# A change to a kernel

A Trainium2 kernel in raw Bass. Each change is traced through the code before it is run; then its result is given, and at the end why.

## The inputs

From the reference program:

~~~python
kernel_name = 'mk_recurrent_d2_jaxref_r8_f5b4fe'
~~~

The reference program's inputs, by name, type and shape:

~~~text
L0_attn_hidden_states: float32 [8, 256, 256]
L0_attn_Wq: float32 [3072, 256]
L0_attn_Wk: float32 [3072, 256]
L0_attn_Wv: float32 [2048, 256]
L0_attn_Wo: float32 [256, 2048]
L0_ffn_wq_gate: int32 [704, 256]
L0_ffn_s_gate: float32 [704]
L0_ffn_wq_up: int32 [704, 256]
L0_ffn_s_up: float32 [704]
L0_ffn_wq_down: int32 [256, 704]
L0_ffn_s_down: float32 [256]
L1_attn_w_qkv: float32 [768, 256]
L1_attn_q_norm_w: float32 [16]
L1_attn_k_norm_w: float32 [16]
L1_attn_w_proj: float32 [256, 256]
L1_attn_b_proj: float32 [256]
L1_ffn_router_w: float32 [8, 256]
L1_ffn_gate_w: float32 [8, 256, 176]
L1_ffn_up_w: float32 [8, 256, 176]
L1_ffn_down_w: float32 [8, 176, 256]
L1_ffn_s_gate_w: float32 [256, 352]
L1_ffn_s_gate_b: float32 [352]
L1_ffn_s_up_w: float32 [256, 352]
L1_ffn_s_up_b: float32 [352]
L1_ffn_s_down_w: float32 [352, 256]
L1_ffn_s_down_b: float32 [256]
~~~

## The kernel

This version passes the check below. Parts that the changes do not touch are left out, as marked.

~~~python
from contextlib import ExitStack
import math
import concourse.bass as bass
from concourse import mybir
F32 = mybir.dt.float32
F32R = mybir.dt.float32r
I32 = mybir.dt.int32
ALU = mybir.AluOpType
ACT = mybir.ActivationFunctionType
AX = mybir.AxisListType
P = 128
D = 256
KC = D // P
NTOK, SEQ, BATCH = 2048, 256, 8
NT = NTOK // P
STEP = 512
NSTEP = NTOK // STEP
TT = STEP // P
# ... lines 19 to 21 left out
HALF = DR // 2
# ... lines 23 to 36 left out
TB = SEQ // P
# ... lines 38 to 40 left out
NCHUNK, CHUNK = 10, 512
# ... lines 42 to 49 left out
class Names:
# ... lines 51 to 54 left out
    def ps(self, name, shape=(P, 512)):
        return self.ctx.enter_context(self.nc.psum_tensor(self.prefix + name, list(shape), F32))
# ... lines 57 to 68 left out
class Shared0:
    def __init__(self, nc, ctx):
        n = Names(nc, ctx, "s0_")
        self.tab = n.sb("tab", [P, 4, SEQ])
        self.xs = n.sb("xs", [P, 2, 2, KC, STEP], F32R)
class Shared1:
    def __init__(self, nc, ctx, sh):
        n = Names(nc, ctx, "s1_")
        self.w = sh.wh[:, 0:6 * D * KC].rearrange("p (q c n) -> p q c n", q=2, c=KC)
        self.pt = sh.wh[:, 6 * D * KC:W_END].rearrange("p (r q n) -> p r q n", r=2, q=2)
# ... lines 79 to 99 left out
def norm_rows(dve, l1, rows):
    for t in range(TB):
        i = dve.tensor_scalar(l1.xt[:, t, :], rows[:, t, :], l1.mv[:, t, 0:1], l1.tmp[:, t:t + 1], ALU.subtract, ALU.mult)
    return i
def stage_first(nc, a, sh, s0, xn_dram, g_dram, wgu_dram, wd_dram, w1_dram, wp_dram):
# ... lines 105 to 107 left out
    NHID, NRAW, NSPLIT = 3, 4, 3
# ... lines 109 to 117 left out
    with ExitStack() as ctx:
# ... lines 119 to 128 left out
        hid = n.sb("hid", [P, NHID, 2, STEP], F32R)
# ... lines 130 to 133 left out
        T = [n.ps(f"turn{i}") for i in range(KC)]
        G = [n.ps(f"gate{i}") for i in range(2)]
        U = [n.ps(f"up{i}") for i in range(2)]
        Y = [n.ps(f"down{i}") for i in range(2)]
        S = {s: n.sem(s) for s in ("id_in", "own", "consts", "ve_ready", "rs_ready", "xn_ready", "turned", "xs_hi", "xs_lo",
                                   "scale_in", "sd_in", "padded", "w_hi", "w_lo", "d_hi", "d_lo", "nqk_raw", "up_full", "act_ready",
                                   "prod", "hid_hi", "hid_lo", "down_done", "y_ready", "y_act", "y_out",
                                   "const_in", "piece_hi", "piece_lo", "rw_hi", "const_done")}
# ... lines 142 to 149 left out
        def piece(i):
# ... lines 151 to 153 left out
            if kind == "g":
                at = slice(m * CHUNK, (m + 1) * CHUNK)
                return from_, sh.wh[:, at], sh.wl[:, at]
            to = split[:, OUT[i] % NSPLIT, :, 0:cols]
            return from_, to[:, 0], to[:, 1]
        with nc.Block() as block:
# ... lines 160 to 230 left out
            def _(pool):
# ... lines 232 to 237 left out
                for K in range(L):
# ... lines 239 to 241 left out
                    for i in PIECE_AT.get(K, []):
                        raw_, hi, lo = piece(i)
                        pool.wait_ge(S["piece_hi"], i + 1)
                        pool.tensor_tensor(lo, raw_, hi, ALU.subtract).then_inc(S["piece_lo"], 1)
# ... lines 246 to 252 left out
            def _(act):
                def weights_hi(k):
                    for i in range(2):
                        if k == 0:
                            act.wait_ge(w_in[i], 16)
                        act.activation(part(i, w[i][:, 0, :], k), part(i, raw[i][:, :], k), ACT.Copy, bias=-128.0).then_inc(S["w_hi"], 1)
                def down_hi(k):
                    if k == 0:
                        act.wait_ge(w_in[2], 32)
                    act.activation(part(2, w[2][:, 0, :], k), part(2, raw[2][:, :], k), ACT.Copy, bias=-128.0).then_inc(S["d_hi"], 1)
                def xs_hi(si):
# ... lines 264 to 267 left out
                    for c in range(KC):
                        act.wait_ge(S["turned"], KC * si + c + 1)
                        act.activation(xs[:, slot, 0, c, :], T[c][:, :], ACT.Copy).then_inc(S["xs_hi"], 1)
# ... lines 271 to 280 left out
                for K in range(L):
# ... lines 282 to 295 left out
                    if K >= NHID:
                        act.wait_ge(S["down_done"], K - NHID + 1)
                    act.activation(hid[:, K % NHID, 0, :], act_g[:, K % 2, :], ACT.Copy).then_inc(S["hid_hi"], 1)
                    for i in PIECE_AT.get(K, []):
# ... lines 300 to 303 left out
                        act.activation(hi, raw_, ACT.Copy).then_inc(S["piece_hi"], 1)
                    if K == 4:
                        act.wait_ge(S["const_in"], 96)
                        act.activation(sh.rw[:, 0, :, :], rr[:, :, :], ACT.Copy).then_inc(S["rw_hi"], 1)
                y_silu(NSTEP - 1)
            @block.vector
            def _(dve):
# ... lines 311 to 327 left out
                def norm_x(si):
# ... lines 329 to 336 left out
                    for t in range(TT):
                        i = dve.tensor_scalar(xn[:, si % 2, t, :], x[:, tiles + t, :], mv[:, t, 0:1], tmp[:, t:t + 1], ALU.subtract, ALU.mult)
                    i.then_inc(S["xn_ready"], 1)
                def xs_lo(si):
                    slot = STEPS[si] % 2
                    for c in range(KC):
                        dve.wait_ge(S["xs_hi"], KC * si + c + 1)
                        dve.tensor_tensor(xs[:, slot, 1, c, :], T[c][:, :], xs[:, slot, 0, c, :], ALU.subtract).then_inc(S["xs_lo"], 1)
                def low_part(i, k):
                    return dve.scalar_tensor_tensor(out=part(i, w[i][:, 1, :], k), in0=part(i, raw[i][:, :], k), scalar=-128.0,
                                                    in1=part(i, w[i][:, 0, :], k), op0=ALU.add, op1=ALU.subtract)
# ... lines 348 to 374 left out
                for K in range(L):
# ... lines 376 to 395 left out
                    dve.tensor_tensor(hid[:, K % NHID, 1, :], act_g[:, K % 2, :], hid[:, K % NHID, 0, :], ALU.subtract)\
                       .then_inc(S["hid_lo"], 1)
                    if K == 5:
                        dve.wait_ge(S["rw_hi"], 1)
                        dve.tensor_tensor(sh.rw[:, 1, :, :], rr[:, :, :], sh.rw[:, 0, :, :], ALU.subtract).then_inc(S["const_done"], 1)
# ... lines 401 to 403 left out
            def _(pe):
                def turn(si):
# ... lines 406 to 427 left out
                def down(K):
# ... lines 429 to 434 left out
                    for tt in range(TT):
                        o = Y[tt // 2][:, (tt % 2) * D:(tt % 2 + 1) * D]
                        hh, hl = (hid[:, K % NHID, q, tt * P:(tt + 1) * P] for q in range(2))
# ... lines 438 to 443 left out
                turn(0)
                for K in range(L):
                    si, k = divmod(K, HT)
                    up(K)
                    if k == 3 and si + 1 < NSTEP:
                        turn(si + 1)
# ... lines 450 to 453 left out
def stage_attention0(nc, a, sh, s0, l1, xn_dram, g_dram, w1_dram, wp_dram, wgu_dram):
    UN = 2 * HG
    N = NST * UN
    NJ = 4
    NRAW = 4
# ... lines 459 to 466 left out
        before = [(FIRST[u], own)] if 0 <= own < NST else []
        after = []
# ... lines 469 to 477 left out
    JOB = {job: i for i, job in enumerate(ORDER)}
# ... lines 479 to 500 left out
    MERGES = {(d, i): 2 * (d - LAST) + i for d in range(LAST, NST) for i in range(2)}
    NEEDS = {"rk0": C_RK, "rq0": C_RQ, "v0": C_V + 1, "q0": C_QK, "k0": C_QK + 1, "q2": C_QK + 2, "k2": C_QK + 3, "o0": C_O + 1}
    with ExitStack() as ctx:
        n_ = Names(nc, ctx, "a0_")
# ... lines 505 to 513 left out
        pr = n_.sb("pr", [P, 2, 2, SEQ])
        pt = n_.sb("pt", [P, 2, 2, 512], F32R)
        ot = n_.sb("ot", [P, 2, HG, STEP], F32R)
        nb, sm, ri = (n_.sb(s, [P, 2, 2]) for s in ("nb", "sm", "ri"))
        PJ = [n_.ps(f"job{i}") for i in range(NJ)]
        PS = [n_.ps(f"score{i}") for i in range(2)]
        PT = n_.ps("turn")
        PO = n_.ps("out")
# ... lines 522 to 524 left out
        S = {s: n_.sem(s) for s in (
            "w_hi", "w_lo", "job_full", "job_free", "job_hi", "rot_add", "rot_hi", "rot_lo", "score_full",
            "max_ready", "exp_ready", "sum_inv", "norm_ready", "turn_full", "turn_hi", "turn_free", "pv_done", "out_hi",
# ... lines 528 to 539 left out
        with nc.Block() as block:
            @block.sync
            def _(sp):
# ... lines 543 to 552 left out
                def stack_k(d, j):
# ... lines 554 to 556 left out
                    for part, copies in ((0, 2), (1, 1)):
                        for r in range(2):
                            for copy in range(copies):
                                at = HALF * (2 * copy + r)
                                sp.dma_start(sk[at:at + HALF, part, j, :].bitcast(F32),
                                             rot["k"][HALF * j:HALF * (j + 1), 2 * (1 - part) + r, :]).then_inc(kstack_in[j], 16)
                def stack_q(d, j):
# ... lines 564 to 566 left out
                    for part in range(2):
                        for r in range(2):
                            at = HALF * (2 * part + r)
                            sp.dma_start(sq[at:at + HALF, j, :].bitcast(F32),
                                         rot["q"][HALF * j:HALF * (j + 1), 2 * (1 - part) + r, :]).then_inc(qstack_in[j], 16)
                def load_rest(d, i):
# ... lines 573 to 577 left out
                    at = extra(d, i, 0) % NRAW
                    sp.dma_start(raw[:, at, :].rearrange("p (t d) -> p t d", t=2),
                                 a["x"][t * P:(t + 2) * P, :].rearrange("(t p) d -> p t d", p=P)).then_inc(raw_in[at], 16)
                    at += 1
                    sp.dma_start(raw[:, at, :], g_dram[d - LAST, :, i]).then_inc(raw_in[at], 16)
# ... lines 583 to 624 left out
            def _(pool):
                def rotate(d, q, i):
                    r = rot[q]
                    pool.wait_ge(S["job_free"], JOB[(f"r{q}1", d)] + 1)
                    pool.tensor_tensor(r[:, 0, :], r[:, 0, :], r[:, 2, :], ALU.subtract).then_inc(S["rot_add"], 1)
                    pool.tensor_tensor(r[:, 1, :], r[:, 1, :], r[:, 3, :], ALU.add).then_inc(S["rot_add"], 1)
                def rotate_lo(d, q, i):
                    r = rot[q]
                    pool.wait_ge(S["rot_hi"], 2 * d + i + 1)
                    pool.tensor_tensor(r[:, 0:2, :].bitcast(F32R), r[:, 0:2, :], r[:, 2:4, :],
                                       ALU.subtract).then_inc(S["rot_lo"], 1)
                def normalise(n):
                    pool.wait_ge(S["sum_inv"], n + 1)
                    e = pr[:, n % 2]
                    pool.tensor_tensor(e, e, ri[:, n % 2, :].unsqueeze(2).broadcast_to([P, 2, SEQ]), ALU.mult)\
                        .then_inc(S["norm_ready"], 1)
                def merge(d, i):
                    acc = sacc[:, (d - LAST) * TT + 2 * i:(d - LAST) * TT + 2 * i + 2, :]
                    k, at = MERGES[d, i], extra(d, i, 0) % NRAW
                    xg = [raw[:, at + j, :].rearrange("p (t d) -> p t d", t=2) for j in range(2)]
                    for j in range(2):
                        pool.wait_ge(raw_in[at + j], 16 * (extra(d, i, j) // NRAW + 1))
# ... lines 647 to 655 left out
                for st, u in SLOTS:
# ... lines 657 to 663 left out
                    if (st, u) in CHUNK_AT:
                        i = CHUNK_AT[st, u]
                        at = slice(CHUNK * (i % NCHUNK), CHUNK * (i % NCHUNK + 1))
                        pool.wait_ge(S["w_hi"], i + 1)
                        pool.tensor_tensor(wl[:, at], raw[:, i % NRAW, :], wh[:, at], ALU.subtract).then_inc(S["w_lo"], 1)
# ... lines 669 to 674 left out
            def _(act):
                def job_hi(job):
                    name, _ = job
                    if name[0] in "qkv":
                        act.wait_ge(S["job_full"], JOB[job] + 1)
                        act.activation(target(job)[0], PJ[JOB[job] % NJ][:, :], ACT.Copy,
                                       scale=SCALE0 if name[0] == "q" else 1.0).then_inc(S["job_hi"], 1)
                def rot_hi(d, q, i):
                    act.wait_ge(S["rot_add"], 4 * d + 2 * i + 2)
                    act.activation(rot[q][:, 2:4, :].bitcast(F32R), rot[q][:, 0:2, :], ACT.Copy).then_inc(S["rot_hi"], 1)
                def exps(n):
                    act.wait_ge(S["max_ready"], n + 1)
                    if n >= 2:
                        act.wait_ge(S["turn_full"], n - 1)
                    for t in range(2):
                        i = act.activation(pr[:, n % 2, t, :], PS[n % 2][:, t * SEQ:(t + 1) * SEQ], ACT.Exp,
                                           bias=nb[:, n % 2, t:t + 1], accum_out=sm[:, n % 2, t:t + 1])
                    i.then_inc(S["exp_ready"], 1)
                def turn_hi(n):
                    act.wait_ge(S["turn_full"], n + 1)
                    if n >= 2:
                        act.wait_ge(S["pv_done"], n - 1)
                    act.activation(pt[:, n % 2, 0, :], PT[:, :], ACT.Copy).then_inc(S["turn_hi"], 1)
                def out_hi(n):
                    act.wait_ge(S["pv_done"], n + 1)
                    act.activation(ot[:, 0, n // 2 % HG, :], PO[:, :], ACT.Copy).then_inc(S["out_hi"], 1)
                for st, u in SLOTS:
# ... lines 702 to 712 left out
                    if 0 <= n < N:
                        turn_hi(n)
                    for job in second:
                        job_hi(job)
                    if (st, u) in CHUNK_AT:
# ... lines 718 to 720 left out
                        act.activation(wh[:, CHUNK * (i % NCHUNK):CHUNK * (i % NCHUNK + 1)], raw[:, i % NRAW, :], ACT.Copy)\
                           .then_inc(S["w_hi"], 1)
            @block.vector
            def _(dve):
                dve.memset(sk[DR:P, 1, :, :].bitcast(F32), 0.0).then_inc(S["zeroed"], 1)
                def job_out(job):
                    name, d = job
                    bank, i = PJ[JOB[job] % NJ], int(name[-1])
                    if name[0] == "r":
# ... lines 730 to 735 left out
                        for s in range(2):
                            m = dve.tensor_tensor(rot[q][:, 2 * half + s, :].rearrange("p (b n) -> p b n", b=2),
                                                  bank[:, :].rearrange("p (b n) -> p b n", b=2),
                                                  tab[:, 2 * "qk".index(q) + (s if half == 0 else 1 - s), :].unsqueeze(1)
                                                  .broadcast_to([P, 2, SEQ]), ALU.mult)
                        m.then_inc(S["job_free"], 1)
                    elif name[0] == "o":
                        dve.wait_ge(S["job_full"], JOB[job] + 1)
                        at = (d % NSTEP) * TT + 2 * i
                        acc = sacc[:, at:at + 2, :]
# ... lines 746 to 751 left out
                    else:
                        hi, lo = target(job)
                        dve.wait_ge(S["job_hi"], SPLIT[job] + 1)
                        if name[0] == "q":
                            dve.scalar_tensor_tensor(out=lo, in0=bank[:, :], scalar=SCALE0, in1=hi, op0=ALU.mult, op1=ALU.subtract)\
                               .then_inc(S["job_free"], 1)
                        else:
                            dve.tensor_tensor(lo, bank[:, :], hi, ALU.subtract).then_inc(S["job_free"], 1)
# ... lines 760 to 773 left out
                def rotate(d, q, i):
                    r = rot[q]
                    dve.wait_ge(S["job_free"], JOB[(f"r{q}1", d)] + 1)
                    dve.tensor_tensor(r[:, 0, :], r[:, 0, :], r[:, 2, :], ALU.subtract).then_inc(S["rot_add"], 1)
                    dve.tensor_tensor(r[:, 1, :], r[:, 1, :], r[:, 3, :], ALU.add).then_inc(S["rot_add"], 1)
                def rotate_lo(d, q, i):
                    r = rot[q]
                    dve.wait_ge(S["rot_hi"], 2 * d + i + 1)
                    dve.tensor_tensor(r[:, 0:2, :].bitcast(F32R), r[:, 0:2, :], r[:, 2:4, :],
                                       ALU.subtract).then_inc(S["rot_lo"], 1)
                for st, u in SLOTS:
# ... lines 785 to 794 left out
                    if 0 <= n - 2 < N and n % 2 == 1:
                        h = (n - 2) // 2
                        dve.wait_ge(S["out_hi"], h + 1)
                        dve.tensor_tensor(ot[:, 1, h % HG, :], PO[:, :], ot[:, 0, h % HG, :], ALU.subtract).then_inc(S["out_free"], 1)
# ... lines 799 to 803 left out
                    if 0 <= n < N:
                        dve.wait_ge(S["turn_hi"], n + 1)
                        dve.tensor_tensor(pt[:, n % 2, 1, :], PT[:, :], pt[:, n % 2, 0, :], ALU.subtract).then_inc(S["turn_free"], 1)
# ... lines 807 to 813 left out
            def _(pe):
                def do_job(job):
                    name, d = job
                    at = JOB[job]
                    if at >= NJ:
                        pe.wait_ge(S["job_free"], at - NJ + 1)
                    if name in NEEDS and d % NSTEP == 0 and d >= NSTEP:
                        pe.wait_ge(S["w_lo"], chunk_count(d // NSTEP, NEEDS[name]))
                    bank = PJ[at % NJ]
# ... lines 823 to 845 left out
                def scores(n):
# ... lines 847 to 855 left out
                    for t in range(2):
                        out = PS[n % 2][:, t * SEQ:(t + 1) * SEQ]
                        a, z = bb * SEQ + t * P, bb * SEQ
                        product(pe, out, (qn[:, h % 2, 0, a:a + P], qn[:, h % 2, 1, a:a + P]),
                                (kn[:, h % 2, 0, z:z + SEQ], kn[:, h % 2, 1, z:z + SEQ]), True, False)
                        pe.matmul(out, sq[:, h, a:a + P], sk[:, 0, h, z:z + SEQ], start=False, stop=False)
                        i = pe.matmul(out, sq[:, h, a:a + P], sk[:, 1, h, z:z + SEQ], start=False, stop=True)
                    i.then_inc(S["score_full"], 1)
                def turn(n):
                    pe.wait_ge(S["norm_ready"], n + 1)
                    if n >= 1:
                        pe.wait_ge(S["turn_free"], n)
                    for kc in range(2):
                        for t in range(2):
                            i = pe.transpose(PT[:, kc * SEQ + t * P:kc * SEQ + (t + 1) * P], pr[:, n % 2, t, kc * P:(kc + 1) * P],
                                             ident[:, :])
                    i.then_inc(S["turn_full"], 1)
                def values(n):
                    d, h, bb = n // UN, n % UN // 2, n % 2
                    pe.wait_ge(S["turn_free"], n + 1)
                    if bb == 0:
                        if n >= 2:
                            pe.wait_ge(S["out_free"], n // 2)
                        pe.wait_ge(S["job_free"], JOB["v3", d] + 1)
                    for kc in range(2):
                        vv = [v[:, d % 2, s, 2 * bb + kc, h * DV:(h + 1) * DV] for s in range(2)]
                        pp = [pt[:, n % 2, s, kc * SEQ:(kc + 1) * SEQ] for s in range(2)]
                        i = product(pe, PO[:, bb * SEQ:(bb + 1) * SEQ], vv, pp, kc == 0, kc == 1)
                    i.then_inc(S["pv_done"], 1)
                for st, u in SLOTS:
                    n = UN * st + u
                    first, second = slot_jobs(st, u)
                    if 0 <= n + 1 < N:
                        scores(n + 1)
                    for job in first:
                        do_job(job)
                    if 0 <= n < N:
                        turn(n)
                    for job in second:
                        do_job(job)
                    if 0 <= n - 1 < N:
                        values(n - 1)
# ... lines 898 to 904 stand in the diff
    UNIT, SLOT_GOAL, EARLY_GOAL = 10, 30.6, 14
    def attn_jobs(n):
        b, u = divmod(n, H1)
        jobs = []
        if b + 1 < BATCH and u in (0, 1, 5):
            jobs.append((("Q0", "Q1", None, None, None, "V")[u], b + 1))
        if u == 3 and b + 2 < BATCH:
            jobs.append(("T", b + 2))
        if u in (3, 4) and b >= 1:
            jobs.append((f"P{u - 3}", b - 1))
        m, r = divmod(n + 4, H1)
        if r % 2 == 0 and 0 <= m < BATCH:
            jobs.append((f"S{r // 2}", m))
        s, r = divmod(n + 12, 2 * H1)
        if r in (0, 5) and 0 <= s < NSTEP:
            jobs.append(("L" if r == 0 else "C", s))
        return jobs
    def cost(job):
        return COST[job[0]] if job[0] in COST else S_
    PIECES = [x for K in range(L + 2) for x in (("G", K), ("D0", K - 2), ("U", K), ("D1", K - 2)) if x[1] >= 0 and not (K >= L and x[1] == K)]
    ITEMS, left, credit = {}, list(PIECES), 0.0
    for n in SLOTS:
        ITEMS[n] = attn_jobs(n)
        if n >= -12:
            credit += (SLOT_GOAL - UNIT if n >= 0 else EARLY_GOAL) - sum(cost(j) for j in ITEMS[n])
            while left and (credit >= cost(left[0]) / 2 or n == SLOTS[-1]):
                credit -= cost(left[0])
                ITEMS[n] = ITEMS[n] + [left.pop(0)]
    AT = {item: n for n in SLOTS for item in ITEMS[n]}
    ORDER = [("T", 0)] + [item for n in SLOTS for item in ITEMS[n] if item[0][0] != "D"]
    JOB = {item: i for i, item in enumerate(ORDER)}
    U_AT = {n: [K for K in range(L) if AT["U", K] == n] for n in SLOTS}
    HID_AT = {n: [K for K in range(L) if AT["U", K] + 1 == n] for n in SLOTS}
    SUM_AT = {AT["D1", MT * (s + 1) - 1] + 1: s for s in range(NSTEP)}
# ... lines 939 to 947 left out
        s, k = step_of(K)
        return s * ME + max(k - NSH, 0)
    def shared_before(K):
        s, k = step_of(K)
        return s * NSH + min(k, NSH)
    def experts(t):
        first, last = t * P // I1, (t * P + P - 1) // I1
        return [(e, max(e * I1 - t * P, 0), min((e + 1) * I1 - t * P, P)) for e in range(first, last + 1)]
    CB_COUNT, at = [], [0] * NCB
    for j in range(ME * NSTEP):
        at[j % NCB] += 16 * len(experts(j % ME))
        CB_COUNT.append(at[j % NCB])
    with ExitStack() as ctx:
        n_ = Names(nc, ctx, "l1_")
        x1, ident, w, wp, pt, wgu, xt = sh.x1, sh.ident, l1.w, l1.wp, l1.pt, l1.wgu, l1.xt
        s1 = n_.sb("s1", [P, 2, TT, D])
        xs = n_.sb("xs", [P, 2, 2, KC, STEP], F32R)
        qk, sqr = n_.sb("qk", [P, TB, 2 * D]), n_.sb("sqr", [P, TB, 2 * D])
        ss, rq, tq, three_halves = (n_.sb(s, [P, 4 * H1]) for s in ("ss", "rq", "tq", "three_halves"))
        stq, stk = n_.sb("stq", [P, TB, H1, 4, D1]), n_.sb("stk", [P, TB, H1, 4, D1])
        zq, sk = n_.sb("zq", [P, NSTK, 2, SEQ], F32R), n_.sb("sk", [P, NSTK, SEQ], F32R)
        vc = n_.sb("vc", [P, 2, TB, H1, D1], F32R)
        vp = n_.sb("vp", [P, TB, VG, VBLK], F32R)
        pr = n_.sb("pr", [P, 3, 2, SEQ])
        ot = n_.sb("ot", [P, 2, VG, SEQ], F32R)
        nb, sm, ri = (n_.sb(s, [P, 3, 2]) for s in ("nb", "sm", "ri"))
        gt, ga = n_.sb("gt", [P, 2, STEP]), n_.sb("ga", [P, 2, STEP])
        gz = n_.sb("gz", [P, STEP])
        hid = n_.sb("hid", [P, NHID, 2, STEP], F32R)
        wd = n_.sb("wd", [P, ND, 2, D], F32R)
        cb = n_.sb("cb", [P, NCB, STEP])
        lg, eq, oh, oh2 = (n_.sb(s, [P, TT, E]) for s in ("lg", "eq", "oh", "oh2"))
        m1 = n_.sb("m1", [P, TT])
        ct = n_.sb("ct", [E, STEP])
# ... lines 982 to 988 stand in the diff
        gu_in = l1.gu_in
        d_in, cb_in = ([n_.sem(f"{s}_in{i}") for i in range(3)] for s in ("d", "cb"))
        ct_stored = [n_.sem(f"ct_stored{i}") for i in range(2)]
        S = {s: n_.sem(s) for s in (
            "own", "consts", "zeroed", "vp_zeroed", "job_full", "xs_hi", "v_hi", "spread",
            "sq_ready", "ms_ready", "newton", "scaled", "weighted", "k_hi", "q_hi", "k_lo", "q_lo",
            "score_full", "max_ready", "exp_ready", "sum_inv", "norm_ready", "turn_full", "turn_hi", "turn_free",
            "pv_done", "out_hi", "out_free", "tanh_ready", "gate_done", "cmul", "hid_hi", "hid_lo", "down_done",
            "lg_exp", "cm_ready", "y_ready", "y_tanh", "y_act", "gated", "merged", "stored")}
        def wait_free(engine, item):
            i = JOB[item]
            engine.wait_ge(job_free[i % NJ], i // NJ + 1)
        def wait_full(engine, item):
            engine.wait_ge(S["job_full"], JOB[item] + 1)
        def bank_of(item):
            return PJ[JOB[item] % NJ] if item in JOB else None
        def free_of(item):
            return job_free[JOB[item] % NJ]
        def tokens(m, t):
            at = (m % 2) * SEQ + t * P
            return slice(at, at + P)
        def heads(t, part, half):
            at = part * D + half * P
            return qk[:, t, at:at + P].rearrange("p (h d) -> p h d", d=D1).unsqueeze(2).broadcast_to([P, 8, 2, D1])
        def half_of(rows, t, half):
            return rows[:, t, 8 * half:8 * half + 8]
        def wait_merged(engine, s):
            engine.wait_ge(S["merged"], 2 * s + 2)
        with nc.Block() as block:
            @block.sync
            def _(sp):
                def load_gu(K):
                    if K >= NGU:
                        sp.wait_ge(S["job_full"], JOB["U", K - NGU] + 1)
                    sp.dma_start(wgu[:, K % NGU].bitcast(F32), wgu_dram[K % MT]).then_inc(gu_in[K % NGU], 16)
                def load_d(K):
                    if K >= ND:
                        sp.wait_ge(S["down_done"], 2 * (K - ND) + 2)
                    sp.dma_start(wd[:, K % ND].bitcast(F32), wd_dram[K % MT]).then_inc(d_in[K % ND], 16)
# ... lines 1028 to 1033 left out
                def load_cb(K):
                    s, k = step_of(K)
                    j = routed_before(K)
                    if j >= NCB:
                        sp.wait_ge(S["cmul"], j - NCB + 1)
                    for e, lo, hi in experts(k - NSH):
                        sp.dma_start(cb[lo:hi, j % NCB, :], ct_dram[s % 2, e:e + 1, :].broadcast_to([hi - lo, STEP]))\
                          .then_inc(cb_in[j % NCB], 16)
# ... lines 1042 to 1061 left out
            def _(pool):
# ... lines 1063 to 1065 left out
                def root_rms(m, i):
# ... lines 1067 to 1073 left out
                    pool.tensor_tensor(tq[:, :], three_halves[:, :], tq[:, :], ALU.subtract).then_inc(S["newton"], 1)
# ... lines 1075 to 1082 left out
                def q_lo(m, half, t):
                    pool.wait_ge(S["q_hi"], 4 * m + 2 * half + t + 1)
                    pool.tensor_tensor(half_of(stq, t, half)[:, :, 1::2, :].bitcast(F32R), heads(t, 0, half),
                                       half_of(stq, t, half)[:, :, 0::2, :], ALU.subtract).then_inc(S["q_lo"], 1)
# ... lines 1087 to 1098 left out
                def normalise(n):
                    pool.wait_ge(S["sum_inv"], n + 1)
                    e = pr[:, n % 3]
                    pool.tensor_tensor(e, e, ri[:, n % 3, :].unsqueeze(2).broadcast_to([P, 2, SEQ]), ALU.mult)\
                        .then_inc(S["norm_ready"], 1)
                def combine(K):
                    j = routed_before(K)
                    wait_free(pool, ("U", K))
                    pool.wait_ge(cb_in[j % NCB], CB_COUNT[j])
                    pool.tensor_tensor(ga[:, K % 2, :], ga[:, K % 2, :], cb[:, j % NCB, :], ALU.mult).then_inc(S["cmul"], 1)
                def hid_lo(K):
                    pool.wait_ge(S["hid_hi"], K + 1)
                    pool.tensor_tensor(hid[:, K % NHID, 1, :], ga[:, K % 2, :], hid[:, K % NHID, 0, :], ALU.subtract).then_inc(S["hid_lo"], 1)
# ... lines 1112 to 1116 left out
                def merge(s, i):
                    at = slice(s * TT + 2 * i, s * TT + 2 * i + 2)
                    yy = y[:, i, :].rearrange("p (t d) -> p t d", t=2)
                    pool.wait_ge(S["gated"], 2 * s + i + 1)
                    pool.tensor_tensor(x1[:, at, :], x1[:, at, :], yy, ALU.add).then_inc(S["merged"], 1)
# ... lines 1122 to 1153 left out
            def _(act):
                def job_out(item):
                    name, m = item
                    bank = bank_of(item)
                    if name == "T":
                        wait_full(act, item)
                        act.activation(xs[:, m // 2 % 2, 0, :, (m % 2) * SEQ:(m % 2 + 1) * SEQ],
                                       bank[:, :].rearrange("p (c n) -> p c n", c=KC), ACT.Copy).then_inc(S["xs_hi"], 1)
                    elif name == "V":
# ... lines 1163 to 1165 left out
                        act.activation(vc[:, 0].rearrange("p t h d -> p (t h d)"), bank[:, :], ACT.Copy).then_inc(S["v_hi"], 1)
# ... lines 1167 to 1171 left out
                    elif name[0] == "S":
                        pair = m * (H1 // 2) + int(name[1])
                        r = pair % NSTK
                        wait_full(act, item)
                        if pair >= NSTK:
                            act.wait_ge(S["score_full"], 2 * (pair - NSTK) + 2)
                        for h in range(2):
                            act.activation(zq[64 * h:64 * h + 64, r, h, :], bank[64 * h:64 * h + 64, 0:SEQ], ACT.Copy)
                        act.activation(sk[:, r, :], bank[:, SEQ:2 * SEQ], ACT.Copy).then_inc(free_of(item), 1)
                    elif name == "C":
                        wait_full(act, item)
                        if m >= 1:
                            act.wait_ge(ct_stored[(m - 1) % 2], 16 * ((m - 1) // 2 + 1))
                        act.activation(ct[:, :], bank[0:E, :], ACT.Copy, scale=0.5).then_inc(free_of(item), 1)
                    elif name == "G":
                        wait_full(act, item)
                        if m >= 2:
                            if is_shared(m - 2):
                                act.wait_ge(S["gate_done"], shared_before(m - 2) + 1)
                            else:
                                wait_free(act, ("G", m - 2))
                        if is_shared(m):
                            k = m % MT
                            if shared_before(m) >= 1:
                                act.wait_ge(S["gate_done"], shared_before(m))
                            act.activation(gz[:, :], bank[:, :], ACT.Identity, bias=sh.half_bias[:, k:k + 1], scale=0.5)
                            act.activation(gt[:, m % 2, :], bank[:, :], ACT.Tanh, bias=sh.half_bias[:, k:k + 1], scale=0.5)\
                               .then_inc(free_of(item), 1)
                        else:
                            act.activation(gt[:, m % 2, :], bank[:, :], ACT.Tanh, scale=0.5).then_inc(S["tanh_ready"], 1)
                def k_hi(m, half):
                    act.wait_ge(S["scaled"], m + 1)
                    if m >= 1:
                        wait_full(act, (f"S{4 * half + 3}", m - 1))
                    for t in range(TB):
                        act.activation(half_of(stk, t, half)[:, :, 0:2, :].bitcast(F32R), heads(t, 1, half), ACT.Copy)\
                           .then_inc(S["k_hi"], 1)
                def q_hi(m, half):
                    act.wait_ge(S["weighted"], m + 1)
                    if m >= 1:
                        wait_full(act, (f"S{4 * half + 3}", m - 1))
                    for t in range(TB):
                        act.activation(half_of(stq, t, half)[:, :, 0::2, :].bitcast(F32R), heads(t, 0, half), ACT.Copy)\
                           .then_inc(S["q_hi"], 1)
                def exps(n):
                    act.wait_ge(S["max_ready"], n + 1)
                    if n >= 3:
                        act.wait_ge(S["turn_full"], n - 2)
                    for t in range(2):
                        i = act.activation(pr[:, n % 3, t, :], PS[n % NPS][:, t * SEQ:(t + 1) * SEQ], ACT.Exp,
                                           bias=nb[:, n % 3, t:t + 1], accum_out=sm[:, n % 3, t:t + 1])
                    i.then_inc(S["exp_ready"], 1)
                def turn_hi(n):
# ... lines 1225 to 1231 stand in the diff
                        wait_full(act, ("P1", g // VG - 1))
                    act.activation(ot[:, 0, g % VG, :], PO[:, 0:SEQ], ACT.Copy).then_inc(S["out_hi"], 1)
                def hid_hi(K):
                    if is_shared(K):
                        wait_free(act, ("U", K))
                    else:
                        act.wait_ge(S["cmul"], routed_before(K) + 1)
                    if K >= NHID:
                        act.wait_ge(S["down_done"], 2 * (K - NHID) + 2)
                    act.activation(hid[:, K % NHID, 0, :], ga[:, K % 2, :], ACT.Copy).then_inc(S["hid_hi"], 1)
                def y_tanh(s):
                    for i in range(2):
                        act.wait_ge(S["y_ready"], 2 * s + i + 1)
                        act.activation(yt[:, i, :], y[:, i, :], ACT.Tanh, scale=0.5).then_inc(S["y_tanh"], 1)
                job_out(("T", 0))
                for n in SLOTS:
                    b, u = divmod(n, H1)
                    s, r = divmod(n + 12, 2 * H1)
                    first, second = halves(n)
                    if 0 <= n - 2 < N:
                        turn_hi(n - 2)
                    if b + 1 < BATCH:
                        if u in (8, 11):
                            k_hi(b + 1, (u - 8) // 3)
                        if u in (9, 12):
                            q_hi(b + 1, (u - 9) // 3)
                    if r == 1 and 0 <= s < NSTEP:
                        wait_free(act, ("L", s))
                        act.activation(lg[:, :, :], lg[:, :, :], ACT.Exp).then_inc(S["lg_exp"], 1)
                    if n >= 6 and (n - 6) % 4 == 0 and (n - 6) // 4 < VG * BATCH:
                        out_hi((n - 6) // 4)
                    if 0 <= n + 1 < N:
                        exps(n + 1)
                    for item in first:
# ... lines 1266 to 1273 left out
            def _(dve):
# ... lines 1275 to 1287 left out
                def job_out(item):
                    name, m = item
                    bank = bank_of(item)
                    if name == "T":
                        at = slice((m % 2) * SEQ, (m % 2 + 1) * SEQ)
                        dve.wait_ge(S["xs_hi"], m + 1)
                        dve.tensor_tensor(xs[:, m // 2 % 2, 1, :, at], bank[:, :].rearrange("p (c n) -> p c n", c=KC),
                                          xs[:, m // 2 % 2, 0, :, at], ALU.subtract).then_inc(free_of(item), 1)
                    elif name == "V":
                        dve.wait_ge(S["v_hi"], m + 1)
                        dve.tensor_tensor(vc[:, 1].rearrange("p t h d -> p (t h d)"), bank[:, :],
                                          vc[:, 0].rearrange("p t h d -> p (t h d)"), ALU.subtract).then_inc(free_of(item), 1)
# ... lines 1300 to 1314 left out
                    elif name == "L":
# ... lines 1316 to 1318 left out
                        dve.tensor_tensor(lg[:, :, :], logits, rows(m1[:, :]), ALU.subtract).then_inc(free_of(item), 1)
# ... lines 1320 to 1354 left out
                def k_lo(m, half):
                    for t in range(TB):
                        dve.wait_ge(S["k_hi"], 4 * m + 2 * half + t + 1)
                        dve.tensor_tensor(half_of(stk, t, half)[:, :, 2:4, :].bitcast(F32R), heads(t, 1, half),
                                          half_of(stk, t, half)[:, :, 0:2, :], ALU.subtract).then_inc(S["k_lo"], 1)
# ... lines 1360 to 1375 left out
                        own(dve.tensor_tensor(eq[:, :, :], eq[:, :, :], ranks, ALU.mult))
                        own(dve.tensor_reduce(m1[:, :], eq[:, :, :], AX.X, ALU.max))
                        own(dve.tensor_tensor(oh2[:, :, :], eq[:, :, :], rows(m1[:, :]), ALU.is_equal))
                        own(dve.tensor_tensor(oh2[:, :, :], oh2[:, :, :], oh[:, :, :], ALU.add))
                    else:
                        own(dve.tensor_tensor(oh2[:, :, :], oh2[:, :, :], lg[:, :, :], ALU.mult))
                        own(dve.tensor_reduce(m1[:, :], oh2[:, :, :], AX.X, ALU.add))
                        own(dve.reciprocal(m1[:, :], m1[:, :]))
                        if s >= 1:
                            wait_full(dve, ("C", s - 1))
                        dve.tensor_tensor(oh[:, :, :], oh2[:, :, :], rows(m1[:, :]), ALU.mult).then_inc(S["cm_ready"], 1)
                def out_lo(g):
                    dve.wait_ge(S["out_hi"], g + 1)
                    dve.tensor_tensor(ot[:, 1, g % VG, :], PO[:, 0:SEQ], ot[:, 0, g % VG, :], ALU.subtract).then_inc(S["out_free"], 1)
                def y_sum(s):
                    for i in range(2):
                        dve.wait_ge(S["down_done"], 2 * (MT * (s + 1) - 1) + i + 1)
                        if s >= 1:
                            dve.wait_ge(S["merged"], 2 * (s - 1) + i + 1)
                        dve.tensor_tensor(y[:, i, :].rearrange("p (t d) -> p t d", t=2), Y[i][:, :].rearrange("p (t d) -> p t d", t=2),
                                          sh.db[:, :].unsqueeze(1).broadcast_to([P, 2, D]), ALU.add).then_inc(S["y_ready"], 1)
                def y_act(s):
                    for i in range(2):
                        dve.wait_ge(S["y_tanh"], 2 * s + i + 1)
                        dve.scalar_tensor_tensor(out=y[:, i, :], in0=yt[:, i, :], scalar=1.0, in1=y[:, i, :],
                                                 op0=ALU.add, op1=ALU.mult).then_inc(S["y_act"], 1)
                job_out(("T", 0))
                norm_x(1)
                dve.memset(zq[64:P, :, 0, :].bitcast(F32), 0.0).then_inc(S["zeroed"], 1)
                dve.memset(zq[0:64, :, 1, :].bitcast(F32), 0.0).then_inc(S["zeroed"], 1)
                for n in SLOTS:
                    b, u = divmod(n, H1)
                    first, second = halves(n)
                    if 0 <= n + 1 < N:
                        dve.wait_ge(S["score_full"], n + 2)
                        dve.tensor_reduce(nb[:, (n + 1) % 3, :], PS[(n + 1) % NPS][:, :].rearrange("p (t k) -> p t k", t=2), AX.X,
# ... lines 1412 to 1418 stand in the diff
                        y_act(SUM_AT[n - 1])
                    if n >= 6 and (n - 6) % 4 == 0 and (n - 6) // 4 < VG * BATCH:
                        out_lo((n - 6) // 4)
                    if 0 <= b + 1 and b + 3 < BATCH and u == 14:
                        stats_x(b + 3)
                    if 0 <= b and b + 2 < BATCH and u == 0:
                        norm_x(b + 2)
                    if b + 1 < BATCH:
                        if u == 2:
                            sum_squares(b + 1)
                        if u == 6:
                            scale_rows(b + 1)
                        if u in (8, 12):
                            k_lo(b + 1, (u - 8) // 4)
                    s, r = divmod(n + 12, 2 * H1)
                    if r in (1, 2, 3) and 0 <= s < NSTEP:
                        routing(s, r - 1)
                    for item in first:
                        job_out(item)
                    if 0 <= n + 1 < N:
                        dve.wait_ge(S["exp_ready"], n + 2)
                        dve.reciprocal(ri[:, (n + 1) % 3, :], sm[:, (n + 1) % 3, :]).then_inc(S["sum_inv"], 1)
                    for item in second:
                        job_out(item)
                if SLOTS[-1] in SUM_AT:
                    y_act(SUM_AT[SLOTS[-1]])
            @block.tensor
            def _(pe):
                def do_item(item):
                    name, m = item
                    if name[0] == "D":
                        half = int(name[1])
                        s, k = step_of(m)
                        pe.wait_ge(S["hid_lo"], m + 1)
                        pe.wait_ge(d_in[m % ND], 16 * (m // ND + 1))
                        if k == 0 and s >= 1:
                            pe.wait_ge(S["y_ready"], 2 * (s - 1) + half + 1)
                        wh, wl = (wd[:, m % ND, q, :] for q in range(2))
                        for tt in (2 * half, 2 * half + 1):
                            o = Y[half][:, (tt % 2) * D:(tt % 2 + 1) * D]
                            hh, hl = (hid[:, m % NHID, q, tt * P:(tt + 1) * P] for q in range(2))
# ... lines 1460 to 1464 left out
                    at = JOB[item]
                    if at >= NJ:
                        pe.wait_ge(job_free[at % NJ], at // NJ)
                    bank = PJ[at % NJ]
                    if name == "T":
                        pe.wait_ge(l1.xn_ready, m + 1)
                        for c in range(KC):
                            for t in range(TB):
                                i = pe.transpose(bank[:, c * SEQ + t * P:c * SEQ + (t + 1) * P], xt[:, t, c * P:(c + 1) * P], ident[:, :])
# ... lines 1474 to 1484 left out
                    elif name[0] == "S":
# ... lines 1486 to 1488 left out
                        for k, rows in enumerate((stq, stk)):
                            for t in range(TB):
                                i = pe.transpose(bank[:, k * SEQ + t * P:k * SEQ + (t + 1) * P],
# ... lines 1492 to 1500 left out
                            wait_free(pe, ("T", 2 * m + j))
                        for t in range(TT):
                            for c in range(KC):
                                i = product(pe, bank[:, t * E:(t + 1) * E], [xs[:, m % 2, q, c, t * P:(t + 1) * P] for q in range(2)],
                                            [sh.rw[:, q, c, :] for q in range(2)], c == 0, c == KC - 1)
                    elif name == "C":
                        pe.wait_ge(S["cm_ready"], m + 1)
                        for t in range(TT):
                            i = pe.transpose(bank[0:E, t * P:(t + 1) * P], oh[:, t, :], ident[:, :])
                    else:
                        s, k = step_of(m)
                        g = "GU".index(name)
                        if k == 0 and g == 0:
                            for j in range(2):
                                wait_free(pe, ("T", 2 * s + j))
                        if g == 0:
                            pe.wait_ge(gu_in[m % NGU], 16 * (m // NGU + 1))
                        for c in range(KC):
                            a = g * 2 * P + c * P
                            i = product(pe, bank[:, :], [wgu[:, m % NGU, q, a:a + P] for q in range(2)],
                                        [xs[:, s % 2, q, c, :] for q in range(2)], c == 0, c == KC - 1)
                    i.then_inc(S["job_full"], 1)
                def scores(n):
                    m, u = divmod(n, H1)
                    r = n // 2 % NSTK
                    if n >= NPS:
                        pe.wait_ge(S["exp_ready"], n - NPS + 1)
                    if n == 0:
                        pe.wait_ge(S["zeroed"], 2)
                    if u % 2 == 0:
                        wait_free(pe, (f"S{u // 2}", m))
                    for t in range(2):
                        i = pe.matmul(PS[n % NPS][:, t * SEQ:(t + 1) * SEQ], zq[:, r, u % 2, t * P:(t + 1) * P], sk[:, r, :],
                                      start=True, stop=True)
# ... lines 1535 to 1545 stand in the diff
                    m, u = divmod(n, H1)
                    a, e = divmod(u, 4)
                    pe.wait_ge(S["turn_free"], n + 1)
                    if e == 0:
                        pe.wait_ge(S["spread"], VG * m + a + 1)
                        if n >= 4:
                            pe.wait_ge(S["out_free"], n // 4)
                    for kc in range(2):
                        for q in range(2):
                            i = pe.matmul(PO[:, 0:SEQ], vp[:, kc, a, e * P:(e + 1) * P], pt[:, n % 2, q, kc * SEQ:(kc + 1) * SEQ],
                                          start=(e == 0 and kc == 0 and q == 0), stop=(e == 3 and kc == 1 and q == 1))
                    i.then_inc(S["pv_done"], 1)
                do_item(("T", 0))
                pe.wait_ge(l1.w_in, 64)
                for n in SLOTS:
                    first, second = halves(n)
                    if 0 <= n + 1 < N:
                        scores(n + 1)
                    for item in first:
                        do_item(item)
                    for item in second:
                        do_item(item)
                    if 0 <= n - 1 < N:
                        turn(n - 1)
                    if 0 <= n - 2 < N:
                        values(n - 2)
def program(nc, a, out):
    xn0 = nc.dram_tensor("xn0_scratch", [NSTEP, P, 2, KC, STEP], F32, kind="Internal").ap()
    g0 = nc.dram_tensor("g0_scratch", [NSTEP, P, 2, 2 * D], F32, kind="Internal").ap()
    w1 = nc.dram_tensor("w1_scratch", [KC, P, 2, 3 * D], F32, kind="Internal").ap()
    wp = nc.dram_tensor("wp_scratch", [2, P, 2, 2 * D], F32, kind="Internal").ap()
    wgu = nc.dram_tensor("wgu_scratch", [MT, P, 2, 2 * D], F32, kind="Internal").ap()
    wd = nc.dram_tensor("wd_scratch", [MT, P, 2, D], F32, kind="Internal").ap()
    ct = nc.dram_tensor("ct_scratch", [2, E, STEP], F32, kind="Internal").ap()
    with ExitStack() as ctx:
        sh = Shared(nc, ctx)
        l1 = Shared1(nc, ctx, sh)
        with ExitStack() as ctx0:
            s0 = Shared0(nc, ctx0)
            stage_first(nc, a, sh, s0, xn0, g0, wgu, wd, w1, wp)
            stage_attention0(nc, a, sh, s0, l1, xn0, g0, w1, wp, wgu)
        stage_layer1(nc, sh, l1, wgu, wd, ct, out)
def tile_weights(gate, up, down):
    import numpy as np
    order = list(range(ME, MT)) + list(range(ME))
# ... lines 1591 to 1599 left out
def rope_tables():
    import numpy as np
    freq = (np.float32(1.0) / np.float32(10000.0) ** (np.arange(0, DR, 2, dtype=np.float32) / np.float32(DR))).astype(np.float32)
    angle = (np.arange(SEQ, dtype=np.float32)[None, :] * freq[:, None]).astype(np.float32)
# ... lines 1604 to 1626 left out
def kernel(**inputs):
# ... lines 1628 to 1662 left out
    return r.results[0]["out_x"].reshape(BATCH, SEQ, D)
~~~

## The check

Each version is built for the chip and then run in the instruction-level simulator with its race detector on. The run must end, and the outputs must be finite and agree with the reference within bounds. A version can fail by a data race, a semaphore race, a deadlock, NaN or inf, wrong values, a read of memory that it has not written, or a refusal by the build. The simulator fills memory that was never written with NaN and refuses most reads of bytes that still belong to an earlier tile.

## Change 1, to the kernel above

~~~diff
--- before.py
+++ after.py
@@ -898,7 +898,7 @@
 def stage_layer1(nc, sh, l1, wgu_dram, wd_dram, ct_dram, out):
     N = BATCH * H1
     L = MT * NSTEP
-    NJ, NPS, NSTK, NGU, ND, NCB, NHID = 3, 1, 3, 3, 3, 3, 3
+    NJ, NPS, NSTK, NGU, ND, NCB, NHID = 2, 1, 3, 3, 3, 3, 3
     SLOTS = range(-H1, N + 5)
     T, Q, V, S_, P_, LOG, CMB, GU, DH = 4, 12, 12, 4, 12, 20, 4, 12, 6
     COST = {"T": T, "Q0": Q, "Q1": Q, "V": V, "P0": P_, "P1": P_, "L": LOG, "C": CMB, "G": GU, "U": GU, "D0": DH, "D1": DH}
@@ -982,7 +982,7 @@
         y, yt = n_.sb("y", [P, 2, 2 * D]), n_.sb("yt", [P, 2, 2 * D])
         PJ = [n_.ps(f"job{i}") for i in range(NJ)]
         PS = [n_.ps(f"score{i}") for i in range(NPS)]
-        PT = n_.ps("turn")
+        PT = [n_.ps(f"turn{i}") for i in range(2)]
         PO = n_.ps("out")
         Y = [n_.ps(f"down{i}") for i in range(2)]
         job_free = [n_.sem(f"job_free{i}") for i in range(NJ)]
@@ -1225,7 +1225,7 @@
                     act.wait_ge(S["turn_full"], n + 1)
                     if n >= 2:
                         act.wait_ge(S["pv_done"], n - 1)
-                    act.activation(pt[:, n % 2, 0, :], PT[:, :], ACT.Copy).then_inc(S["turn_hi"], 1)
+                    act.activation(pt[:, n % 2, 0, :], PT[n % 2][:, :], ACT.Copy).then_inc(S["turn_hi"], 1)
                 def out_hi(g):
                     act.wait_ge(S["pv_done"], 4 * g + 4)
                     if g >= VG:
@@ -1412,7 +1412,7 @@
                                           ALU.max, negate=True).then_inc(S["max_ready"], 1)
                     if 0 <= n - 2 < N:
                         dve.wait_ge(S["turn_hi"], n - 1)
-                        dve.tensor_tensor(pt[:, n % 2, 1, :], PT[:, :], pt[:, n % 2, 0, :], ALU.subtract).then_inc(S["turn_free"], 1)
+                        dve.tensor_tensor(pt[:, n % 2, 1, :], PT[n % 2][:, :], pt[:, n % 2, 0, :], ALU.subtract).then_inc(S["turn_free"], 1)
                     if n in SUM_AT:
                         y_sum(SUM_AT[n])
                     if n - 1 in SUM_AT:
@@ -1535,11 +1535,11 @@
                     i.then_inc(S["score_full"], 1)
                 def turn(n):
                     pe.wait_ge(S["norm_ready"], n + 1)
-                    if n >= 1:
-                        pe.wait_ge(S["turn_free"], n)
+                    if n >= 2:
+                        pe.wait_ge(S["turn_free"], n - 1)
                     for kc in range(2):
                         for t in range(2):
-                            i = pe.transpose(PT[:, kc * SEQ + t * P:kc * SEQ + (t + 1) * P], pr[:, n % 3, t, kc * P:(kc + 1) * P],
+                            i = pe.transpose(PT[n % 2][:, kc * SEQ + t * P:kc * SEQ + (t + 1) * P], pr[:, n % 3, t, kc * P:(kc + 1) * P],
                                              ident[:, :])
                     i.then_inc(S["turn_full"], 1)
                 def values(n):
~~~

### Trace

**Step 1. The diff, hunk by hunk.**
- Hunk 1: `NJ` goes from 3 to 2. This reaches `PJ`, the list `job_free`, `JOB[item] % NJ`, `i // NJ + 1` and the PE's `at // NJ`.
- Hunk 2: `PT` becomes a list of two PSUM tensors, `turn0` and `turn1`.
- Hunk 3: ACT `turn_hi(n)` reads `PT[n % 2]`.
- Hunk 4: DVE in slot n reads `PT[n % 2]` for head n - 2.
- Hunk 5: PE `turn(n)` waits `turn_free` >= n - 1 from n >= 2, and writes `PT[n % 2]`.

**Step 2. Does PSUM still hold the stage?** `ps` allocates `[P, 512]` F32, which is 2 KiB per partition, one bank. Before: 3 job + 1 score + 1 turn + 1 out + 2 down = 8. After: 2 + 1 + 2 + 1 + 2 = 8. The Trainium skill's PSUM page gives 8 banks of 2 KiB per partition, so the space is exactly used. The printed stage 0 tensors live inside `ctx0`, which ends before `stage_layer1` is called. SBUF does not grow, and one semaphore fewer is taken.

**Step 3. Do the three users of `PT` agree on the bank?** Head 0: `turn(0)` writes `PT[0]`, ACT `turn_hi(0)` reads `PT[0]`, and DVE handles it in slot 2 through `PT[2 % 2]`, which is `PT[0]`. Head 1: the DVE handles it in slot 3, giving `PT[1]`. The last head is 127 if `H1` is 16, as `u == 14` and `P1` indices suggest; the DVE reaches it at slot 129, odd, and 127 is odd. n - 2 and n always share parity, so the slot index is harmless for any `H1`.

**Step 4. Can `turn(n)` overwrite a bank still being read?** `turn(2)` waits `turn_free` >= 1. Only the printed DVE subtract increments it, once per head, so value 1 means head 0's subtract has completed. That subtract waited `turn_hi` >= 1, so ACT's read of `PT[0]` is complete too. `turn(1)` has no wait and writes `PT[1]`, fresh in this stage. Middle, n = 60: waits 59, meaning heads 0 to 58 are done; head 58 was the last user of `PT[0]`. Last, n = 127: waits 126, meaning head 125 is done. Head 126 may still be read then, but from `PT[0]` while the PE writes `PT[1]`. The skill's PSUM page says that different banks do not collide, so the new overlap is legal.

**Step 5. What did the dropped wait order besides `PT`?** The old `turn(n)` came after the low half of head n - 1.
- `pt` has two slots. `turn_hi(n)` writes `pt[n % 2, 0]` after `pv_done` >= n - 1, that is after `values(n - 2)`. The DVE write to `pt[n % 2, 1]` follows `turn_hi` n + 1, so it inherits that.
- `values(n)` waits for its own `turn_free` >= n + 1, independent of the wait in `turn`.
- `pr` has three slots. `exps(n)` waits `turn_full` >= n - 2, which is `turn(n - 3)` complete, the last reader of that slot.
- `ri[n % 3]`: the reciprocal for n follows `exp_ready` n + 1, which follows `turn(n - 3)`, which followed `norm_ready` n - 2 from Pool. The old reader is finished.
- `nb` and `sm`: `scores(n)` waits `exp_ready` >= n with `NPS` = 1, so the DVE maximum for n is behind `exps(n - 1)`.

Nothing printed leaned on the stronger wait.

**Step 6. Can the turn path hang?** PE in slot n runs `scores(n + 1)`, jobs, `turn(n - 1)`, `values(n - 2)`. `turn(n - 1)` needs `turn_free` n - 2, supplied by the DVE in slot n - 1. The requirement is looser than before, and no new wait appears.

**Step 7. Are the job-bank counts right with two banks?** `JOB[("T", 0)]` is 0. Jobs 0 and 1 take banks 0 and 1 without waiting. Job 2 waits `job_free[0]` >= 1, released by job 0. Job 3 waits `job_free[1]` >= 1. Job 101 waits `job_free[1]` >= 50; jobs 1, 3, ..., 99 are 50 releases. `wait_free` for job 101 asks for 51, its own release included. ACT and DVE both increment these semaphores, but job i + 2 cannot be issued before job i's release, so increments on one bank are ordered.

**Step 8. Does a release of job i depend on the PE reaching job i + 2 or later?** This is the place where two banks could hang.
- "T": ACT copy, then DVE subtract. "V": the same pair. "C" and "S": ACT.
- "S" waits `score_full` 2 * (pair - 3) + 2. Pair p is transposed in slot 2p - 4, while heads 2p - 6 and 2p - 5 were scored in slots 2p - 7 and 2p - 6. Earlier on the PE.
- "L": the DVE releases it in its own handler.
- Shared "G": ACT releases after the tanh, having waited `gate_done` only for earlier shared tiles. The increment of `gate_done` is left out; an earlier tile's `U` precedes this `G` in `PIECES`.
- Routed "G": ACT raises `tanh_ready`, and the release is in left-out lines.

**Step 9. Could the routed "G" be held until "U" is full?** If so, the order G, X, U would hang with two banks. With three banks, G, X, Y, U would hang likewise. Slots begin with attention jobs: u = 3 gives T and P0, u = 0 gives Q0 and S2, and u = 4 can give P1, S4 and L. A G at a slot's end with its U in such a slot puts two or three jobs between, and the split of 36 cost units per tile over about 20 per slot makes that common. The passing version therefore points to a release in G's own handler. The ACT line `wait_free(act, ("G", m - 2))` supports this: it guards `gt`, so one operation reads `gt` and frees the bank.

**Step 10. Do the slot-order waits between engines form a ring?** In slot n, before job `first`, ACT needs `turn_full` n - 1 and `max_ready` n + 2. The PE gave `turn(n - 2)` in slot n - 1 and scores n + 1 at the head of slot n. The DVE's reciprocal between `first` and `second` needs `exps(n + 1)`, which ACT runs ahead of its jobs. The DVE in slot n needs `turn_hi` n - 1, first in ACT's slot. `y_sum` needs a D1 of the previous slot. ACT and DVE take jobs in PE order, so each release needs only PE work already issued. The place of `hid_hi` and the rest of ACT's tail is left out; U(K - 2) and G(K) lie at least two slots apart, so a hold through `ga` looks resolved by then.

**Step 11. Values and legality.** The transpose output, ACT Copy and DVE subtract keep shape `[P, 512]` and type; each reads one PSUM operand. `scores` and `values` arithmetic is untouched.

**Step 12. Weighing.** The riskiest new access is PE `turn(n)` writing `PT[n % 2]` while head n - 1 is still being read; `pe.wait_ge(S["turn_free"], n - 1)` together with the bank split closes it. The residual risk is a hang with `NJ` = 2 in an unseen handler. The forecast is a pass.

Verdict before the run: it passes the check (chance of passing: 86 in 100).

### Result

The version passed the check. It also gave the right result on a Trainium2 chip.

## Why change 1 passed

A near version failed with a data race:

~~~text
PsumBankConflict: PSUM bank conflict (core 0): Activation READ(l1_turn) and the earlier PE WRITE(l1_turn) both use PSUM bank 4, partitions 0-31, and nothing orders them: the earlier instruction is PE instruction #5650 and engine Activation is only synchronized with PE instructions through #5648.
Prior Instruction I-18072 :  PE Matmult out=[dt.float32@l1_turn_set+384:[[512, 128], [1, 128]]] in=[dt.float32@s_ident_set:[[128, 128], [1, 128]], dt.float32@l1_pr_set+384:[[1536, 128], [1, 128]]] start_tensor_calc=True stop_tensor_calc=True is_transpose=True tile_size=(128, 128) tile_position=(0, 0)  update:S[l1_turn_full]++1
[cut]
~~~

From that version to this one (the hunks that bear on the fault; 3 others are left out):

~~~diff
--- before.py
+++ after.py
@@ -983,5 +983,5 @@
         PJ = [n_.ps(f"job{i}") for i in range(NJ)]
         PS = [n_.ps(f"score{i}") for i in range(NPS)]
-        PT = n_.ps("turn")
+        PT = [n_.ps(f"turn{i}") for i in range(2)]
         PO = n_.ps("out")
         Y = [n_.ps(f"down{i}") for i in range(2)]
@@ -1223,10 +1223,8 @@
                     i.then_inc(S["exp_ready"], 1)
                 def turn_hi(n):
+                    act.wait_ge(S["turn_full"], n + 1)
                     if n >= 2:
                         act.wait_ge(S["pv_done"], n - 1)
-                    for kc in range(2):
-                        at = slice(kc * SEQ, (kc + 1) * SEQ)
-                        act.wait_ge(S["turn_full"], 2 * n + kc + 1)
-                        act.activation(pt[:, n % 2, 0, at], PT[:, at], ACT.Copy).then_inc(S["turn_hi"], 1)
+                    act.activation(pt[:, n % 2, 0, :], PT[n % 2][:, :], ACT.Copy).then_inc(S["turn_hi"], 1)
                 def out_hi(g):
                     act.wait_ge(S["pv_done"], 4 * g + 4)
@@ -1414,8 +1412,6 @@
                                           ALU.max, negate=True).then_inc(S["max_ready"], 1)
                     if 0 <= n - 2 < N:
-                        for kc in range(2):
-                            at = slice(kc * SEQ, (kc + 1) * SEQ)
-                            dve.wait_ge(S["turn_hi"], 2 * (n - 2) + kc + 1)
-                            dve.tensor_tensor(pt[:, n % 2, 1, at], PT[:, at], pt[:, n % 2, 0, at], ALU.subtract).then_inc(S["turn_free"], 1)
+                        dve.wait_ge(S["turn_hi"], n - 1)
+                        dve.tensor_tensor(pt[:, n % 2, 1, :], PT[n % 2][:, :], pt[:, n % 2, 0, :], ALU.subtract).then_inc(S["turn_free"], 1)
                     if n in SUM_AT:
                         y_sum(SUM_AT[n])
@@ -1540,14 +1536,15 @@
                 def turn(n):
                     pe.wait_ge(S["norm_ready"], n + 1)
+                    if n >= 2:
+                        pe.wait_ge(S["turn_free"], n - 1)
                     for kc in range(2):
-                        if n >= 1:
-                            pe.wait_ge(S["turn_free"], 2 * (n - 1) + kc + 1)
                         for t in range(2):
-                            i = pe.transpose(PT[:, kc * SEQ + t * P:kc * SEQ + (t + 1) * P], pr[:, n % 3, t, kc * P:(kc + 1) * P],
+                            i = pe.transpose(PT[n % 2][:, kc * SEQ + t * P:kc * SEQ + (t + 1) * P], pr[:, n % 3, t, kc * P:(kc + 1) * P],
                                              ident[:, :])
-                        i.then_inc(S["turn_full"], 1)
+                    i.then_inc(S["turn_full"], 1)
                 def values(n):
                     m, u = divmod(n, H1)
                     a, e = divmod(u, 4)
+                    pe.wait_ge(S["turn_free"], n + 1)
                     if e == 0:
                         pe.wait_ge(S["spread"], VG * m + a + 1)
~~~

The riskiest new access is `turn(n)` transposing into `PT[n % 2]` while ACT and DVE may still be on head n - 1. The two heads now use different PSUM tensors, each a full 2 KiB bank. The earlier user of the same bank is head n - 2, and `pe.wait_ge(S["turn_free"], n - 1)` waits for its DVE subtract, which itself waited for ACT's copy.

The near version shows the other half of the protection. It kept one `PT` and signalled each 256-column half separately. ACT's first copy needed only `turn_full` at `2 * n + kc + 1`, so it could read the lower half while the PE wrote the upper half. The message fits: the PE write is at `l1_turn_set+384`, the last transpose of `kc` 1, instruction #5650, while ACT is synchronized only through #5648, two transposes earlier. Here `turn_full` rises once, after all four transposes, and ACT waits `n + 1`.

The rule is on the Trainium skill's PSUM page: two engines in one bank and quadrant collide even at disjoint columns, and different banks do not. The message applies the same rule.

With `NJ` = 2 the banks total 2 + 1 + 2 + 1 + 2 = 8, and job i + 2 waits for job i's release.

The trace in hindsight. The forecast was right. Step 4 decided it: `turn_free` >= n - 1 covers the last user of the same bank, and the neighbouring head sits in the other bank.

Two steps are false in words. Step 4 says "`turn(1)` has no wait"; it waits for `norm_ready` >= 2 and lacks only a `turn_free` wait. Step 11 says of the transpose, the ACT copy and the DVE subtract that "each reads one PSUM operand"; that holds for the copy and the subtract, while the transpose reads `pr` and `ident` from SBUF and only writes PSUM.

Steps 8 to 10 rested on left-out lines: the release of a routed "G", the increment of `gate_done` and ACT's tail. Step 9 inferred the release from the passing three-bank version. The completed run settles that two job banks do not hang this program, though not which unseen line frees the bank. The reported chip run gave the right result too.

To carry over. When a PSUM tile shared by PE, ACT and DVE is double-buffered or signalled in parts, check that overlapping work falls in different banks or quadrants, since separate columns of one bank and quadrant are not enough, and that the reuse wait reaches the last reader of that same bank.
